# A change to a kernel

A Trainium2 kernel in raw Bass. Each change is traced through the code before it is run; then its result is given, and at the end why.

## The inputs

From the reference program:

~~~python
kernel_name = 'mk_seq_postln_d1_jaxref_r4_d74a36'
~~~

The reference program's inputs, by name, type and shape:

~~~text
L0_attn_x: float32 [4, 2048, 256]
L0_attn_W1q: float32 [256, 256]
L0_attn_b1q: float32 [256]
L0_attn_W2q: float32 [256, 256]
L0_attn_b2q: float32 [256]
L0_attn_W1k: float32 [256, 256]
L0_attn_b1k: float32 [256]
L0_attn_W2k: float32 [256, 256]
L0_attn_b2k: float32 [256]
L0_attn_W1v: float32 [256, 256]
L0_attn_b1v: float32 [256]
L0_attn_W2v: float32 [256, 256]
L0_attn_b2v: float32 [256]
L0_attn_ln_w: float32 [256]
L0_attn_ln_b: float32 [256]
L0_ffn_ln_gamma: float32 [256]
L0_ffn_ln_beta: float32 [256]
L0_ffn_mu: float32 [256, 16, 16]
L0_ffn_scale: float32 [1]
L0_ffn_w1: float32 [16, 256, 64]
L0_ffn_b1: float32 [16, 64]
L0_ffn_w2: float32 [16, 64, 256]
L0_ffn_b2: float32 [16, 256]
~~~

## The kernel

This version passes the check below. Parts that the changes do not touch are left out, as marked.

~~~python
from contextlib import ExitStack
import concourse.bass as bass
from concourse import mybir
F32 = mybir.dt.float32
F32R = mybir.dt.float32r
ALU = mybir.AluOpType
ACT = mybir.ActivationFunctionType
P = 128
GT = 4
LN_EPS = 1e-5
NORM_EPS = 1e-12
BANK = 512
QUAD, FOUR = 32, 4
def build(nc, x, xT, W1q, b1q, W2qT_b, W1k, b1k, W2kT_b, W1v, b1v, W2v, b2v, ln_w, ln_b,
          gamma, beta, mu, scale, w1, b1, w2, b2, out):
    B, T, D = x.shape
# ... lines 17 to 19 left out
    KB = D // P
    SB = ES // P
    TILES = B * T // P
    GROUPS = TILES // GT
    GB = GROUPS // B
# ... lines 25 to 30 left out
    out_t = out.rearrange("b (t p) d -> p (b t) d", p=P)
    top = ExitStack()
    with top:
# ... lines 34 to 38 left out
        with nc.sbuf_tensor("ET_hi", [P, GROUPS, SB * GT, P], F32R) as place:
            ET_hi = place
        x1_all = sb("x1_all", [P, TILES, D])
# ... lines 42 to 50 left out
        xn = [xn_all[:, q * GT * (D + 1):(q + 1) * GT * (D + 1)].rearrange("p (t d) -> p t d", t=GT)
# ... lines 52 to 86 left out
        PAIRS = E // 2
# ... lines 88 to 109 left out
        def take_statistics(dve, a, r):
            dve.wait_ge(chunk_done, GT * a + 2 * r + 2)
            nc.vector.bn_stats(st_o[:, r, :], out_pair(r).rearrange("p t d -> p d t")).then_inc(o_stats, 1)
        def take_deviation(dve, a, r):
            dve.wait_ge(o_stats, 2 * a + r + 1)
            nc.vector.tensor_scalar(ve_o[:, 2 * r:2 * r + 2],
                                    st_o[:, r, :].rearrange("p (t s) -> p t s", s=3)[:, :, 2],
                                    1.0 / D, LN_EPS * SCORE_DIV2, ALU.mult, ALU.add).then_inc(o_ve, 1)
        def weight_out(a, c):
            mean = st_o[:, c // 2, 3 * (c % 2) + 1:3 * (c % 2) + 2]
            nc.vector.scalar_tensor_tensor(out=out_tile(c), in0=out_tile(c), scalar=mean, in1=lnw_rows[:, :],
                                           op0=ALU.subtract, op1=ALU.mult).then_inc(o_weighted, 1)
        def add_out(dve, a, c):
# ... lines 123 to 127 left out
            nc.vector.scalar_tensor_tensor(out=z, in0=out_tile(c), scalar=rs_o[:, c:c + 1], in1=z,
                                           op0=ALU.mult, op1=ALU.add).then_inc(z_ready, 1)
# ... lines 130 to 135 left out
        def invert_o(pool, a, r):
            pool.wait_ge(o_ve, 2 * a + r + 1)
            pair = slice(2 * r, 2 * r + 2)
            pool.tensor_tensor(rs_o[:, pair], ve_o[:, pair], minus_half[:, pair], ALU.pow).then_inc(o_rs, 1)
        def pair_moments(st):
            return st.rearrange("p r (t s) -> p (r t) s", s=3)
        def z_deviation(dve, a, p):
# ... lines 143 to 145 left out
            nc.vector.tensor_scalar(ve_z[:, p, :], pair_moments(st_z[:, p, :, :])[:, :, 2], 1.0 / D, LN_EPS,
                                    ALU.mult, ALU.add).then_inc(z_ve, 1)
# ... lines 148 to 152 left out
        def apply_z(act, a, p, tiles):
            act.wait_ge(z_shift, a + 1)
            for t in tiles:
                xt = x1_all[:, bass.ds(GT * a + t, 1), :].rearrange("p o d -> p (o d)")
                nc.scalar.activation(xt, xt, ACT.Identity, scale=r_z[:, p, t:t + 1],
                                     bias=nm_z[:, p, t:t + 1]).then_inc(x1_ready, 1)
# ... lines 159 to 161 left out
        def invert_x1(pool, a, p):
            pool.wait_ge(z_rs, a + 1)
            pool.tensor_tensor(vinv[:, :], r_z[:, p, :], r_z[:, p, :], ALU.mult).then_inc(z_vinv, 1)
            pool.wait_ge(z_vinv, a + 1)
            pool.tensor_tensor(var_x1[:, :], var_z[:, p, :], vinv[:, :], ALU.mult).then_inc(x1_var, 1)
            pool.wait_ge(x1_var, a + 1)
            pool.tensor_tensor(ve_x1[:, :], var_x1[:, :], eps_cols[:, :], ALU.add).then_inc(x1_ve, 1)
# ... lines 169 to 171 left out
        def scale_tokens(k, q):
            for t in range(GT):
                tile = GT * k + t
                nc.vector.scalar_tensor_tensor(
                    out=xn[q][:, t, 0:D], in0=x1_all[:, bass.ds(tile, 1), :].rearrange("p o d -> p (o d)"),
                    scalar=r2_all[:, bass.ds(tile, 1)], in1=g_rows[:, :],
                    op0=ALU.mult, op1=ALU.mult).then_inc(tok_scaled, 1)
        def add_beta(engine, k, q):
            if k == 1:
                engine.wait_ge(tok_weighted, 1)
            else:
                engine.wait_ge(tok_scaled, GT if k == 0 else GT * k)
            engine.tensor_tensor(xn[q][:, :, 0:D], xn[q][:, :, 0:D],
                               b_rows[:, :].unsqueeze(1).to_broadcast([P, GT, D]), ALU.add).then_inc(xn_ready, 1)
# ... lines 186 to 191 left out
        def floor_norms(dve, k, q):
            dve.wait_ge(n2_ready, GT * k + GT + 1)
            nc.vector.tensor_scalar(n2_low[:, q, :], n2[:, q, :], NORM_EPS ** 2, None, ALU.max
                                    ).then_inc(n2_floored, 1)
# ... lines 196 to 198 left out
        def turn_xn(pe, k, q):
# ... lines 200 to 202 left out
            for kb in range(KB):
                for t in range(GT):
                    last = nc.tensor.transpose(xnT_ps[kb][:, t * P:(t + 1) * P],
                                               xn[q][:, t, kb * P:(kb + 1) * P], ident[:, :])
            last.then_inc(xnT_done, 1)
        def round_xnT(act, k, q):
# ... lines 209 to 216 stand in the diff
        with ExitStack() as attn:
            def asb(name, shape, dt=F32):
                return sb(name, shape, dt, attn)
# ... lines 220 to 222 left out
            staged = x1_all[:, TILES - 16:TILES, :].rearrange("p t d -> p (t d)")
# ... lines 224 to 347 left out
            K_SLOT, V_SLOT = 0, 3
# ... lines 349 to 352 left out
            tail_hi = [state_hi, h_hi[:, K_SLOT, :, 0:D], h_hi[:, K_SLOT, :, D:2 * D], h_hi[:, V_SLOT, :, 0:D]]
            tail_lo = [state_lo, h_lo[:, K_SLOT, :, 0:D], h_lo[:, K_SLOT, :, D:2 * D], h_lo[:, V_SLOT, :, 0:D]]
# ... lines 355 to 368 left out
            def _(sp):
                def load_x(g):
                    sp.dma_start(x1_all[:, bass.ds(g * GT, GT), :], x_t[:, bass.ds(g * GT, GT), :]).then_inc(x_loaded, 16)
# ... lines 372 to 417 left out
            def _(pool):
# ... lines 419 to 436 left out
                def add_ln_b(g, pairs=range(2)):
# ... lines 438 to 440 left out
                    for r in pairs:
                        xp = x1_all[:, bass.ds(g * GT + 2 * r, 2), :]
                        pool.tensor_tensor(xp, xp, lnb_rows[:, :].unsqueeze(1).to_broadcast([P, 2, D]),
                                           ALU.add).then_inc(xb_ready, 1)
# ... lines 445 to 448 left out
                def split_ktok(g, m):
                    pool.wait_ge(ktok_rounded, 2 * g + m + 1)
                    pair = slice(2 * m, 2 * m + 2)
                    pool.tensor_tensor(ktok_lo[:, pair, :], k_tok[:, pair, 0:D], ktok_hi[:, pair, :].bitcast(F32),
                                       ALU.subtract).then_inc(ktok_split, 1)
                def split_v(g, m):
                    pool.wait_ge(v_rounded, 2 * g + m + 1)
                    pair = slice(2 * m, 2 * m + 2)
                    pool.tensor_tensor(v_lo[:, pair, :], v_tok[:, pair, :], v_hi[:, pair, :].bitcast(F32),
                                       ALU.subtract).then_inc(v_split, 1)
                def split_vsum(g, m):
                    pool.wait_ge(vsum_rounded, 2 * g + m + 1)
                    pair = slice(2 * m, 2 * m + 2)
# ... lines 462 to 466 left out
                def scale_mu():
                    pool.wait_ge(mu_copied, 1)
                    pool.tensor_tensor(mu_unit[:, :, :], mu_in[:, :, :],
                                       mu_rows_sb.unsqueeze(1).to_broadcast([P, KB, ES]), ALU.mult
# ... lines 471 to 475 left out
                def weight_tokens(q):
                    pool.wait_ge(tok_divided, GT)
                    pool.tensor_tensor(xn[q][:, :, 0:D], xn[q][:, :, 0:D],
                                       g_rows[:, :].unsqueeze(1).to_broadcast([P, GT, D]), ALU.mult
                                       ).then_inc(tok_weighted, 1)
# ... lines 481 to 488 stand in the diff
                        split_vsum(a, 0)
                    if attend and settle:
                        invert_z(pool, a - 1, j % 2)
                        invert_x1(pool, a - 1, j % 2)
                    if attend and not settle:
# ... lines 494 to 498 left out
                    if attend and settle:
# ... lines 500 to 530 left out
            def _(act):
# ... lines 532 to 535 left out
                def bias(n, m):
# ... lines 537 to 546 left out
                def hidden(g, j, n, m):
# ... lines 548 to 552 left out
                    nc.scalar.activation(exact, ps, ACT.Gelu, bias=bias(n, m)).then_inc(h_rounded, 1)
# ... lines 554 to 557 left out
                def round_ktok(g):
# ... lines 559 to 561 left out
                    for m in range(2):
                        pair = slice(2 * m, 2 * m + 2)
                        nc.scalar.copy(ktok_hi[:, pair, :], k_tok[:, pair, 0:D]).then_inc(ktok_rounded, 1)
                def round_vsum(g, m):
                    act.wait_ge(v_summed, GT * g + 2 * m + 1)
                    pair = slice(2 * m, 2 * m + 2)
                    nc.scalar.copy(vsum_hi[:, pair, :], v_sum[:, pair, :]).then_inc(vsum_rounded, 1)
                def round_v(g, m):
                    act.wait_ge(v_biased, 2 * g + m + 1)
                    pair = slice(2 * m, 2 * m + 2)
                    nc.scalar.copy(v_hi[:, pair, :], v_tok[:, pair, :]).then_inc(v_rounded, 1)
# ... lines 573 to 576 left out
                def round_state(ba, i, to=state_hi):
                    act.wait_ge(state_updated, CB * ba + i)
                    nc.scalar.copy(to[:, :, :], state_halves).then_inc(state_rounded, 1)
                def divide_tokens(k, q, tiles):
# ... lines 581 to 583 left out
                    for t in tiles:
                        tile = GT * k + t
                        nc.scalar.activation(xn[q][:, t, 0:D], x1_all[:, tile, :], ACT.Copy,
                                             scale=r2_all[:, tile:tile + 1]).then_inc(tok_divided, 1)
# ... lines 588 to 592 left out
                def mu_factors():
                    act.wait_ge(mu_rs, 1)
                    nc.scalar.activation(mu_fac[:, :], mu_inv[:, :], ACT.Copy, scale=scale_col[:, :]).then_inc(mu_scaled, 1)
                    act.wait_ge(mu_scaled, 1)
                    for sblk in range(SB):
                        nc.scalar.activation(mu_diag[:, sblk, :], ident[:, :], ACT.Copy,
                                             scale=mu_fac[:, sblk:sblk + 1]).then_inc(mu_spread, 1)
# ... lines 600 to 609 left out
                def body(g, j, ba, attend=True, project=True, settle=True, more=True):
# ... lines 611 to 629 left out
                    def follow(c):
                        i = GT * ja + c
                        if i + 1 < TB:
                            round_state(ba, i + 1)
# ... lines 634 to 637 left out
                    if attend and not settle:
                        mu_factors()
                        copy_mu_rows()
                    if attend:
                        round_masked(a)
# ... lines 643 to 650 stand in the diff
                    if attend:
                        round_vsum(a, 1)
                    hidden(g, j, WV1, 0)
                    if attend:
                        follow(1)
# ... lines 656 to 660 left out
                    if attend:
                        follow(2)
                        if settle and more:
# ... lines 664 to 683 left out
            def _(pe):
# ... lines 685 to 771 left out
                def scores(a, chunks):
                    if chunks[0] == 0:
                        if not (isinstance(a, int) and a == 0):
                            pe.wait_ge(masked_split, a)
                        pe.wait_ge(h_rounded, 6 * a + 4)
                    for c in chunks:
                        if c % 2 == 0:
                            pe.wait_ge(kT_moved[c // 2], 16 * FOUR * a + 16 * FOUR)
                        toks = slice(c * P, (c + 1) * P)
                        for kb in range(KB):
                            last = nc.tensor.matmul(scores_ps[:, toks], kT[:, c // 2, kb, c % 2, :], hq[:, kb, toks],
                                                    start=(kb == 0), stop=(kb == KB - 1))
                    if chunks[-1] == GT - 1:
                        last.then_inc(scores_done, 1)
                def read_state(ba, i, c, p, start, stop, hi=state_hi, lo=state_lo):
                    pe.wait_ge(state_split, CB * ba + i)
                    if c == 0:
                        pe.wait_ge(hkq_split, 4 * (GB * ba + i // GT) + 4)
                    toks = slice(c * P, (c + 1) * P)
                    for kb in range(KB):
                        last = split3(out_tile(c), (h_hi[:, p, kb, toks], h_lo[:, p, kb, toks]),
                                      (hi[:, kb, :], lo[:, kb, :]), start and kb == 0, stop and kb == KB - 1, shared=True)
                    return last
# ... lines 795 to 811 left out
                def carry(a, c, start):
                    pe.wait_ge(vsum_split, 2 * a + c // 2 + 1)
                    if isinstance(a, int) and a == 0 and c == 1:
                        pe.wait_ge(ones_rounded, 1)
                    nc.tensor.matmul(out_tile(c), ones_r[:, :], vsum_hi[:, c, :], start=start, stop=False,
                                     skip_group_check=True)
                    nc.tensor.matmul(out_tile(c), ones_r[:, :], vsum_lo[:, c, :], start=False, stop=False,
                                     skip_group_check=True)
                def chunk(a, ja, ba, c, p, updated=False):
# ... lines 821 to 831 left out
                    else:
                        attend_chunk(a, c, True, False)
                        carry(a, c, False)
                        last = read_state(ba, i, c, p, False, True)
# ... lines 836 to 838 left out
                def last_chunks(a, ja, ba, p):
                    i = GT * ja
                    def update(c):
                        pe.wait_ge(state_split, CB * ba + i + c)
                        update_state(a, c, False)
# ... lines 844 to 852 stand in the diff
                    scores(a, (0, 1))
                    update(0)
                    scores(a, (2, 3))
# ... lines 856 to 890 left out
                def body(g, j, ba, attend=True, project=True, settle=True, more=True):
# ... lines 892 to 904 left out
                    if opening:
                        scores(a, (0, 1))
                    elif attend:
                        scores(a, range(GT))
                    if not attend:
# ... lines 910 to 917 stand in the diff
                    if opening:
                        update_state(a, 0, True)
                    elif attend:
                        chunk(a, ja, ba, 0, p)
                    hidden(g, j, WV1, 0)
                    if opening:
                        chunk(a, ja, ba, 0, p, updated=True)
                    if attend:
                        chunk(a, ja, ba, 1, p)
# ... lines 927 to 945 left out
            def _(dve):
# ... lines 947 to 952 left out
                def bias(n, m):
# ... lines 954 to 972 left out
                def spread_b2k():
                    dve.wait_ge(fold_loaded, 16 * 2)
                    for kb in range(KB):
                        nc.vector.tensor_scalar(b2k_wide[:, kb, :], ones[:, :], w2k_in[:, kb, D:D + 1], None,
                                                ALU.mult).then_inc(b2k_spread, 1)
# ... lines 978 to 996 left out
                def bias_v(g, j, m):
# ... lines 998 to 1000 left out
                    nc.vector.tensor_tensor(v_tok[:, 2 * m:2 * m + 2, :],
                                            job_bank(j, V2[m])[:, :].rearrange("p (t d) -> p t d", t=2),
                                            b2v_rows[:, :].unsqueeze(1).to_broadcast([P, 2, D]),
                                            ALU.add).then_inc(v_biased, 1)
# ... lines 1005 to 1018 left out
                def close_sum(g, j):
                    if j < GB - 1:
                        dve.wait_ge(v_summed, GT * g + GT - 1)
                        dve.wait_ge(vsum_split, 2 * g + 1)
                        nc.vector.scalar_tensor_tensor(out=v_sum[:, 0, :], in0=v_tok[:, GT - 1, :],
                                                       scalar=k_tok[:, GT - 1, D:D + 1], in1=v_sum[:, GT - 1, :],
                                                       op0=ALU.mult, op1=ALU.add).then_inc(v_summed, 1)
# ... lines 1026 to 1036 left out
                def split_state(ba, i, hi=state_hi, lo=state_lo):
                    dve.wait_ge(state_rounded, CB * ba + i)
# ... lines 1039 to 1044 left out
                def exponent_shift():
                    dve.wait_ge(moe_loaded, 16 * 6)
                    nc.vector.tensor_scalar(shift[:, :], scale_col[:, :], -1.0, None, ALU.mult).then_inc(scale_neg, 1)
                    dve.wait_ge(scale_neg, 1)
                    nc.vector.tensor_tensor(shift[:, :], shift[:, :], scale_col[:, :], ALU.min).then_inc(shift_ready, 1)
                def body(g, j, ba, attend=True, project=True, settle=True, more=True):
                    a, ja = g - 1, (j - 1) % GB
                    p = ja % 2
                    def follow(c):
                        i = GT * ja + c + 1
                        if i < TB:
                            split_state(ba, i)
# ... lines 1057 to 1062 left out
                    if attend:
                        split_masked(a)
                    if attend:
                        sum_v(a, ja, 1)
# ... lines 1067 to 1077 stand in the diff
                        exponent_shift()
                    if attend:
                        if settle:
                            shift_z(dve, a - 1, 1 - p)
                        pair_statistics(dve, a, 0)
                        follow(1)
# ... lines 1084 to 1123 left out
                        z_statistics(a, p, 1)
                        z_deviation(dve, a, p)
                def last_body(a, ba):
# ... lines 1127 to 1132 stand in the diff
                    tail_state(2)
                    sum_v(a, ja, 2)
# ... lines 1135 to 1143 stand in the diff
                split_first_x()
                dve.wait_ge(masks_ready, 1)
                spread_b2k()
# ... lines 1147 to 1151 left out
                body(1, 1, 0, settle=False)
                with dve.Fori(0, B - 1) as b:
# ... lines 1154 to 1166 left out
        with ExitStack() as moe:
            def msb(name, shape, dt=F32):
                return sb(name, shape, dt, moe)
            def msem(name):
                return sem(name, moe)
            with nc.sbuf_tensor("ET_lo", [P, GROUPS, SB * GT, P], F32R) as place:
# ... lines 1173 to 1175 left out
            rinv = msb("rinv", [P, TILES])
            blank = msb("blank", [P, 12])
            with nc.sbuf_tensor("x1_over_xnT", [P, 2, GT, D], F32) as place:
# ... lines 1179 to 1183 left out
            SPLIT = (1, 2, 3)
            FIRST = GB * SPLIT[0]
            SPLIT_GROUPS = range(FIRST, GB * SPLIT[-1] + GB)
            AGAIN = 2 * GB
            x1_spill = nc.dram_tensor("x1_spill", [len(SPLIT_GROUPS), P, GT, D], F32, kind="Internal").ap()
            x1_again = [e_turn[0][:, :, :, :, :].rearrange("p f s t c -> p (f s t c)"),
# ... lines 1190 to 1193 left out
            x1_again = {FIRST + n: place.rearrange("p (t d) -> p t d", d=D) for n, place in enumerate(x1_again)}
            x1_spilled = [msem(f"x1_spilled{i}") for i in range(2)]
            x1_reloaded = [msem(f"x1_reloaded{i}") for i in range(2)]
            e_rounded = msem("e_rounded")
            e_split = msem("e_split")
            so_split = msem("so_split")
# ... lines 1200 to 1205 left out
            with nc.sbuf_tensor("so_hi", [P, B, SB, D], F32R) as place:
                so_hi = place
            w1_sb = msb("w1_sb", [P, KB, E, H])
            w1_loaded = msem("w1_loaded")
            w2_loaded = msem("w2_loaded")
            ones_set = msem("ones_set")
            logits_done = msem("logits_done")
            e_ready = msem("e_ready")
            e_turned = msem("e_turned")
            e_moved = [msem(f"e_moved{i}") for i in range(2)]
            tile_folded = msem("tile_folded")
            half_folded = msem("half_folded")
            rinv_ready = msem("rinv_ready")
            colinv_ready = msem("colinv_ready")
            slot_in_ready = msem("slot_in_ready")
            slot_in_turned = msem("slot_in_turned")
            slot_inT_ready = msem("slot_inT_ready")
# ... lines 1223 to 1228 left out
            hs_block = [hs.rearrange("p r (b e s) -> p r b e s", b=B, e=2)[w * H:(w + 1) * H, :, :, w, :]
                        for w in range(2)]
            hs_blank = [hs.rearrange("p r (b e s) -> p r b e s", b=B, e=2)[w * H:(w + 1) * H, :, :, 1 - w, :]
                        for w in range(2)]
            hs_blanked = msem("hs_blanked")
# ... lines 1234 to 1236 left out
            hs_done = msem("hs_done")
            hs_biased = msem("hs_biased")
            hs_ready = msem("hs_ready")
            soT_done = msem("soT_done")
            soT_ready = msem("soT_ready")
# ... lines 1242 to 1252 stand in the diff
            y_added = msem("y_added")
            y_stats = msem("y_stats")
# ... lines 1255 to 1266 stand in the diff
                for kb in range(KB):
                    sp.dma_start(w1_sb[:, kb, :, :], w1[:, kb * P:(kb + 1) * P, :].rearrange("e p h -> p e h")
                                 ).then_inc(w1_loaded, 16)
                def exchange_e(g):
                    sp.wait_ge(e_turned, GT * g + 2 * GT)
                    for j in range(FOUR):
                        quad = slice(QUAD * j, QUAD * j + QUAD)
# ... lines 1274 to 1276 left out
                def spill_x1(g):
# ... lines 1278 to 1281 left out
                    sp.dma_start(x1_spill[n], x1_all[:, GT * g:GT * g + GT, :]).then_inc(x1_spilled[n % 2], 16)
                def reload_x1(g):
# ... lines 1284 to 1294 left out
                    sp.dma_start(x1_again[g], x1_spill[n]).then_inc(x1_reloaded[n % 2], 16)
                for g in range(GROUPS):
                    if g + GB - 1 in SPLIT_GROUPS:
# ... lines 1298 to 1304 left out
                for g in range(FIRST, AGAIN):
                    reload_x1(g)
                for k in range(LAST):
# ... lines 1308 to 1324 stand in the diff
                    pool.wait_ge(e_rounded, g - FIRST + 1)
                    exact = ET_all[:, g, :, :]
                    pool.tensor_tensor(ET_lo[:, g, :, :], exact, ET_hi[:, g, :, :].bitcast(F32), ALU.subtract
                                       ).then_inc(e_split, 1)
                def route(b, last):
                    for q in range(GB):
# ... lines 1331 to 1335 left out
                        if not (last and q >= GB - 3):
                            add_beta(pool, GB * b + q + 3, (q + 3) % GB)
                        if GB * b + q - 2 in SPLIT_GROUPS and not (last and q == GB - 1):
                            split_e(GB * b + q - 2)
                        if b == 0 and q == 0:
                            xp = x1_all[:, GT * (GROUPS - 1) + 2:GT * GROUPS, :]
                            pool.tensor_tensor(xp, xp, lnb_rows[:, :].unsqueeze(1).to_broadcast([P, 2, D]),
                                               ALU.add).then_inc(xb_ready, 1)
# ... lines 1344 to 1353 left out
                for b in range(1, B - 1):
                    route(b, last=False)
                route(B - 1, last=True)
# ... lines 1357 to 1360 left out
                    pool.memset(hs_blank[w], 0.0).then_inc(hs_blanked, 1)
                pool.wait_ge(hs_blanked, 2)
                for g in range(GROUPS - GB + 1, GROUPS):
# ... lines 1364 to 1381 stand in the diff
                    tiles = slice(2 * pair, 2 * pair + 2)
# ... lines 1383 to 1390 stand in the diff
            def _(act):
                def exps(b, t):
                    q = t // GT % GB
# ... lines 1394 to 1396 left out
                    nc.scalar.activation(e_tok[:, t % 4, :], log_ps[t % 2][:, 0:ES], ACT.Exp, bias=shift[:, :],
                                         scale=xinv[:, q, t % GT:t % GT + 1],
# ... lines 1399 to 1441 left out
                route(B - 1, last=True)
                for half in range(2):
# ... lines 1444 to 1446 left out
                    pairs = slice(half * PAIRS // 2, (half + 1) * PAIRS // 2)
                    nc.scalar.activation(hs[:, pairs, :], hs[:, pairs, :], ACT.Gelu).then_inc(hs_ready, 1)
                round_e(GROUPS - 1)
                for n in range(4):
                    act.wait_ge(so_done, n + 1)
                    nc.scalar.copy(so_hi[:, n, :, :] if n in SPLIT else so[:, n, :, :], so_ps[n][:, :].rearrange("p (s d) -> p s d", s=SB)
# ... lines 1453 to 1482 stand in the diff
                def logits(b, t):
                    q = t // GT % GB
                    toks = slice((t % GT) * P, (t % GT + 1) * P)
                    if t % GT == 0:
# ... lines 1487 to 1536 left out
                for r in range(PAIRS):
                    pe.wait_ge(slot_inT_ready, SB * B + 1 + r // 4)
# ... lines 1539 to 1555 left out
                for n in range(B):
                    pe.wait_ge(soT_ready, 3 * B + n + 1)
# ... lines 1558 to 1565 left out
                for k in range(GROUPS):
                    for t in range(GT):
                        if k == 0:
                            pe.wait_ge(so_ready, t + 1)
                        if k > 1 and t < SUMMED:
                            pe.wait_ge(y_summed, SUMMED * (k - 2) + t + 1)
# ... lines 1572 to 1591 left out
            def _(dve):
# ... lines 1593 to 1641 left out
                def normalise_slots(b):
                    if b < B - 1:
                        dve.wait_ge(tile_folded, TB * b + 2 * TB)
                    for s in range(SB):
# ... lines 1646 to 1651 left out
                        nc.vector.tensor_scalar(slot_in[:, s, :], fold_ps(b)[s][:, 0:D], colinv[:, s:s + 1], None,
                                                ALU.mult).then_inc(slot_in_ready, 1)
                    nc.vector.reciprocal(rinv[:, bass.ds(TB * b, TB)], rsum[:, bass.ds(TB * b, TB)]
                                         ).then_inc(rinv_ready, 1)
# ... lines 1656 to 1669 left out
                for half in range(2):
                    dve.wait_ge(hs_done, half + 1)
                    pairs = slice(half * PAIRS // 2, (half + 1) * PAIRS // 2)
                    for w in range(2):
                        rows = slice(w * H, (w + 1) * H)
                        ps = bank[2 + half][rows, :].rearrange("p (r b e s) -> p r b e s", b=B, e=2, s=S)
                        nc.vector.tensor_tensor(hs_block[w][:, pairs, :, :], ps[:, :, :, w, :],
                                                b1T[rows, pairs].unsqueeze(2).unsqueeze(3).to_broadcast(
                                                    [H, PAIRS // 2, B, S]), ALU.add).then_inc(hs_biased, 1)
                for half in range(2):
                    for db in range(KB):
                        dve.wait_ge(soT_done, KB * half + db + 1)
                        eh = slice(half * E // 2, (half + 1) * E // 2)
                        for n in range(B):
                            nc.vector.tensor_tensor(
                                soT[:, db, n, half * P:(half + 1) * P].rearrange("p (r e s) -> p r e s", e=2, s=S),
                                bank[(4, 0)[db] + half][:, :].rearrange("p (r n e s) -> p r n e s", n=B, e=2, s=S
                                                                        )[:, :, n, :, :],
                                b2T[:, db, eh].rearrange("p (r e) -> p r e", e=2).unsqueeze(3
                                    ).to_broadcast([P, PAIRS // 2, 2, S]), ALU.add).then_inc(soT_ready, 1)
                for n in SO_ORDER:
                    dve.wait_ge(so_ready, n + 1)
# ... lines 1692 to 1768 stand in the diff
_NAMES = ["L0_attn_" + n for n in _INS[:15]] + ["L0_ffn_" + n for n in _INS[15:]]
def kernel(**inputs):
    import numpy as _np
# ... lines 1772 to 1791 left out
~~~

## The check

Each version is built for the chip and then run in the instruction-level simulator with its race detector on. The run must end, and the outputs must be finite and agree with the reference within bounds. A version can fail by a data race, a semaphore race, a deadlock, NaN or inf, wrong values, a read of memory that it has not written, or a refusal by the build. The simulator fills memory that was never written with NaN and refuses most reads of bytes that still belong to an earlier tile.

## Change 1, to the kernel above

~~~diff
--- before.py
+++ after.py
@@ -209,8 +209,8 @@
             act.wait_ge(xnT_done, k + 1)
             for kb in range(KB):
                 nc.scalar.copy(xnT_hi[q % 2][:, kb, :], xnT_ps[kb][:, :]).then_inc(xnT_rounded, 1)
-        def split_xnT(dve, k, q):
-            for kb in range(KB):
+        def split_xnT(dve, k, q, halves=range(KB)):
+            for kb in halves:
                 dve.wait_ge(xnT_rounded, KB * k + kb + 1)
                 nc.vector.tensor_tensor(xnT_lo[q % 2][:, kb, :], xnT_ps[kb][:, :],
                                         xnT_hi[q % 2][:, kb, :].bitcast(F32), ALU.subtract).then_inc(xnT_split, 1)
@@ -481,8 +481,8 @@
                 def body(g, j, ba, attend=True, project=True, settle=True, more=True):
                     a = g - 1
                     if not project:
+                        add_beta(pool, 1, 1)
                         split_vsum(a, 1)
-                        add_beta(pool, 1, 1)
                         invert_norms(pool, 0, 0, minus_half[:, :])
                         return
                     if attend:
@@ -643,8 +643,10 @@
                     else:
                         round_m()
                     hidden(g, j, WQ1, 0)
+                    if attend and not settle:
+                        follow(0)
                     hidden(g, j, WQ1, 1)
-                    if attend:
+                    if attend and settle:
                         follow(0)
                     if attend and not settle:
                         round_mu()
@@ -844,9 +846,9 @@
                     def read(c):
                         if c % 2 == 0:
                             pe.wait_ge(z_ready, GT * a + c + 2)
-                        carry(a, c, c % 2 == 0)
-                        read_state(ba, i + c, c, p, False, False, tail_hi[c], tail_lo[c])
+                        read_state(ba, i + c, c, p, c % 2 == 0, False, tail_hi[c], tail_lo[c])
                     def attend(c):
+                        carry(a, c, False)
                         attend_chunk(a, c, False, True).then_inc(chunk_done, 1)
                     pe.wait_ge(k_biased, GT * a + GT)
                     turn_xn(pe, 0, 0)
@@ -910,8 +912,8 @@
                         fold_weights()
                     hidden(g, j, WQ1, 0)
                     if opening:
+                        scores(a, (2, 3))
                         spread_mu_factors()
-                        scores(a, (2, 3))
                     hidden(g, j, WQ1, 1)
                     if opening:
                         pe.wait_ge(mu_copied, 1)
@@ -1067,11 +1069,14 @@
                         sum_v(a, ja, 2)
                     if not attend:
                         split_m()
+                    if attend and not settle:
+                        follow(0)
                     split_h(g, j, WQ1, 0)
                     if not more:
                         scale_tokens(0, 0)
                     if attend:
-                        follow(0)
+                        if settle:
+                            follow(0)
                         close_sum(a, ja)
                     split_h(g, j, WQ1, 1)
                     if not attend:
@@ -1127,6 +1132,7 @@
                     ja, p = (GB - 1), (GB - 1) % 2
                     def tail_state(c):
                         split_state(ba, GT * ja + c, tail_hi[c], tail_lo[c])
+                    floor_norms(dve, 0, 0)
                     tail_state(1)
                     mask_scores(a)
                     sum_v(a, ja, 1)
@@ -1135,9 +1141,9 @@
                     split_masked(a)
                     add_out(dve, a - 1, 2)
                     add_out(dve, a - 1, 3)
+                    split_xnT(dve, 0, 0, (0,))
                     tail_state(3)
-                    floor_norms(dve, 0, 0)
-                    split_xnT(dve, 0, 0)
+                    split_xnT(dve, 0, 0, (1,))
                     dve.wait_ge(v_split, 2 * GROUPS)
                     scale_tokens(2, 2)
                 split_weight(WK1)
@@ -1242,11 +1248,15 @@
             so_ps = [bank[n] for n in (6, 7, 2, 3)]
             so_done = msem("so_done")
             so_ready = msem("so_ready")
-            y = xn
+            y = {k: x1_again[k] if k in SPLIT_GROUPS else x1_all[:, GT * k:GT * k + GT, :] for k in range(GROUPS)}
+            scaled = [xn[q][:, GT - 1, 0:D] for q in range(GB)]
             st_y = msb("st_y", [P, 2, 2, 6])
             ve_y = msb("ve_y", [P, 2, GT])
             rs_y = msb("rs_y", [P, 2, GT])
             nm_y = msb("nm_y", [P, 2, GT])
+            drift_y = msb("drift_y", [P, 2, GT])
+            minus_one = msb("minus_one", [P, GT])
+            minus_set = msem("minus_set")
             mixed = msem("mixed")
             y_summed = msem("y_summed")
             mix_scaled = msem("mix_scaled")
@@ -1255,12 +1265,14 @@
             y_ve = msem("y_ve")
             y_rs = msem("y_rs")
             y_shift = msem("y_shift")
+            y_drift = msem("y_drift")
             y_normed = msem("y_normed")
             stored = [msem(f"stored{q}") for q in range(GB)]
             mix_ps = [bank[0:4], bank[4:8]]
             SUMMED = GT - 1
             LAST = GROUPS - 1
             last_normed = msem("last_normed")
+            last_stored = msem("last_stored")
             block = moe.enter_context(nc.Block())
             @block.sync
             def _(sp):
@@ -1308,17 +1320,21 @@
                     if k + AGAIN in SPLIT_GROUPS:
                         reload_x1(k + AGAIN)
                     sp.wait_ge(y_normed, GT * k + GT)
-                    sp.dma_start(out_t[:, GT * k:GT * k + GT, :], y[k % GB][:, :, 0:D]).then_inc(stored[k % GB], 16)
-                sp.wait_ge(last_normed, 3)
-                sp.dma_start(out_t[:, GT * LAST + 2:GT * LAST + 4, :], y[LAST % GB][:, 2:4, 0:D]
-                             ).then_inc(stored[LAST % GB], 16)
+                    if k >= GB:
+                        sp.wait_ge(stored[k % GB], 16 * (k // GB))
+                    sp.dma_start(out_t[:, GT * k:GT * k + GT, :], y[k]).then_inc(stored[k % GB], 16)
+                sp.wait_ge(last_normed, GT)
+                sp.dma_start(out_t[:, GT * LAST + 2:GT * LAST + 4, :], y[LAST][:, 2:4, :]
+                             ).then_inc(last_stored, 16)
+                sp.wait_ge(last_stored, 16)
                 for q in range(GB):
-                    sp.wait_ge(stored[q], 16 * B + (16 if q == LAST % GB else 0))
+                    sp.wait_ge(stored[q], 16 * B)
             @block.gpsimd
             def _(pool):
                 for n, (starts, at) in enumerate(((e_ready, 2), (tile_folded, TB), (e_turned, GT),
                                                   (slot_inT_ready, SB))):
                     pool.memset(blank[:, n:n + 1], 0.0).then_inc(starts, at)
+                pool.memset(minus_one[:, :], -1.0).then_inc(minus_set, 1)
                 for q in range(GB):
                     pool.memset(xn[q][:, :, D:D + 1], 1.0).then_inc(ones_set, 1)
                 def split_e(g):
@@ -1364,18 +1380,26 @@
                     split_e(g)
                 def add_residual(k):
                     pool.wait_ge(mix_scaled, k + 1)
-                    if k > 0:
-                        pool.wait_ge(y_shift, k)
-                    yk = y[k % GB][:, SUMMED, 0:D]
-                    x1 = x1_all[:, GT * k + SUMMED, :]
                     if k in SPLIT_GROUPS:
                         pool.wait_ge(x1_reloaded[(k - FIRST) % 2], 16 * ((k - FIRST) // 2 + 1))
-                        x1 = x1_again[k][:, SUMMED, :]
-                    pool.tensor_tensor(yk, yk, x1, ALU.add).then_inc(y_added, 1)
+                    pool.tensor_tensor(y[k][:, SUMMED, :], scaled[k % GB], y[k][:, SUMMED, :], ALU.add
+                                       ).then_inc(y_added, 1)
                 def invert_deviation(k):
+                    if k > 1:
+                        pool.wait_ge(y_normed, GT * (k - 1))
                     pool.wait_ge(y_ve, k + 1)
                     pool.tensor_tensor(rs_y[:, k % 2, :], ve_y[:, k % 2, :], minus_half[:, :], ALU.pow
                                        ).then_inc(y_rs, 1)
+                def shift_y(k):
+                    if k == 0:
+                        pool.wait_ge(minus_set, 1)
+                    pool.tensor_tensor(drift_y[:, k % 2, :],
+                                       st_y[:, k % 2, :, :].rearrange("p r (t s) -> p (r t) s", s=3)[:, :, 1],
+                                       minus_one[:, :], ALU.mult).then_inc(y_drift, 1)
+                    pool.wait_ge(y_rs, k + 1)
+                    pool.wait_ge(y_drift, k + 1)
+                    pool.tensor_tensor(nm_y[:, k % 2, :], drift_y[:, k % 2, :], rs_y[:, k % 2, :], ALU.mult
+                                       ).then_inc(y_shift, 1)
                 def invert_pair_deviation(pair):
                     pool.wait_ge(y_normed, GT * (LAST - 1))
                     pool.wait_ge(y_ve, LAST + pair + 1)
@@ -1383,8 +1407,13 @@
                     pool.tensor_tensor(rs_y[:, LAST % 2, tiles], ve_y[:, LAST % 2, tiles], minus_half[:, 0:2], ALU.pow
                                        ).then_inc(y_rs, 1)
                 for k in range(LAST):
+                    if k > 0:
+                        invert_deviation(k - 1)
                     add_residual(k)
-                    invert_deviation(k)
+                    if k > 0:
+                        shift_y(k - 1)
+                invert_deviation(LAST - 1)
+                shift_y(LAST - 1)
                 for pair in range(2):
                     invert_pair_deviation(pair)
             @block.scalar
@@ -1453,30 +1482,28 @@
                                    ).then_inc(so_ready, 1)
                 def scale_mix(k):
                     if k >= GB:
-                        act.wait_ge(stored[k % GB], 16 * (k // GB))
+                        act.wait_ge(y_added, k - GB + 1)
                     act.wait_ge(mixed, GT * k + SUMMED + 1)
                     tile = GT * k + SUMMED
-                    nc.scalar.activation(y[k % GB][:, SUMMED, 0:D], mix_ps[k % 2][SUMMED][:, 0:D], ACT.Copy,
+                    nc.scalar.activation(scaled[k % GB], mix_ps[k % 2][SUMMED][:, 0:D], ACT.Copy,
                                          scale=rinv[:, tile:tile + 1]).then_inc(mix_scaled, 1)
-                def norm_y(k):
+                def norm_y(k, tiles):
                     act.wait_ge(y_shift, k + 1)
-                    for t in range(GT):
-                        yt = y[k % GB][:, t, 0:D]
+                    for t in tiles:
+                        yt = y[k][:, t, :]
                         nc.scalar.activation(yt, yt, ACT.Identity, scale=rs_y[:, k % 2, t:t + 1],
                                              bias=nm_y[:, k % 2, t:t + 1]).then_inc(y_normed, 1)
                 act.wait_ge(rinv_ready, B)
                 for k in range(LAST):
                     scale_mix(k)
+                    if k > 1:
+                        norm_y(k - 2, (2, 3))
                     if k > 0:
-                        norm_y(k - 1)
-                norm_y(LAST - 1)
-                act.wait_ge(y_shift, LAST + 1)
-                yt = y[LAST % GB][:, 1, 0:D]
-                nc.scalar.activation(yt, yt, ACT.Identity, scale=rs_y[:, LAST % 2, 1:2],
-                                     bias=nm_y[:, LAST % 2, 1:2]).then_inc(y_normed, 1)
-                act.wait_ge(last_normed, 1)
-                act.wait_ge(y_normed, GT * LAST + 1)
-                act.dma_start(out_t[:, GT * LAST:GT * LAST + 2, :], y[LAST % GB][:, 0:2, 0:D]
+                        norm_y(k - 1, (0, 1))
+                norm_y(LAST - 2, (2, 3))
+                norm_y(LAST - 1, range(GT))
+                act.wait_ge(last_normed, 2)
+                act.dma_start(out_t[:, GT * LAST:GT * LAST + 2, :], y[LAST][:, 0:2, :]
                               ).then_inc(stored[LAST % GB], 16)
             @block.tensor
             def _(pe):
@@ -1692,77 +1719,62 @@
                     nc.vector.tensor_tensor(so_lo[n - SPLIT[0]],
                                             so_ps[n][:, :].rearrange("p (s d) -> p s d", s=SB),
                                             so_hi[:, n, :, :].bitcast(F32), ALU.subtract).then_inc(so_split, 1)
-                def sum_y(k, tiles=range(SUMMED)):
-                    if k >= GB:
-                        dve.wait_ge(stored[k % GB], 16 * (k // GB))
+                def sum_y(k, tiles):
                     if k in SPLIT_GROUPS:
                         dve.wait_ge(x1_reloaded[(k - FIRST) % 2], 16 * ((k - FIRST) // 2 + 1))
                     for t in tiles:
                         tile = GT * k + t
                         dve.wait_ge(mixed, tile + 1)
                         nc.vector.scalar_tensor_tensor(
-                            out=y[k % GB][:, t, 0:D], in0=mix_ps[k % 2][t][:, 0:D], scalar=rinv[:, tile:tile + 1],
-                            in1=x1_again[k][:, t, :] if k in SPLIT_GROUPS else x1_all[:, tile, :],
-                            op0=ALU.mult, op1=ALU.add).then_inc(y_summed, 1)
-                def y_statistics(k):
-                    for pair in range(2):
-                        dve.wait_ge(y_summed, SUMMED * k + 2 + pair)
-                        if pair == 1:
-                            if k == LAST - 1:
-                                sum_y(LAST, (0,))
-                            dve.wait_ge(y_added, k + 1)
-                        nc.vector.bn_stats(st_y[:, k % 2, pair, :],
-                                           y[k % GB][:, 2 * pair:2 * pair + 2, 0:D].rearrange("p t d -> p d t")
-                                           ).then_inc(y_stats, 1)
+                            out=y[k][:, t, :], in0=mix_ps[k % 2][t][:, 0:D], scalar=rinv[:, tile:tile + 1],
+                            in1=y[k][:, t, :], op0=ALU.mult, op1=ALU.add).then_inc(y_summed, 1)
+                def moments(k, pairs):
+                    return st_y[:, k % 2, pairs, :].rearrange("p r (t s) -> p (r t) s", s=3)
+                def y_pair_statistics(k, pair):
+                    dve.wait_ge(y_summed, SUMMED * k + 2 * pair + (1 if pair == 1 and k < LAST else 2))
+                    if pair == 1 and k < LAST:
+                        dve.wait_ge(y_added, k + 1)
+                    if pair == 0 and k > 1:
+                        dve.wait_ge(y_shift, k - 1)
+                    nc.vector.bn_stats(st_y[:, k % 2, pair, :],
+                                       y[k][:, 2 * pair:2 * pair + 2, :].rearrange("p t d -> p d t")
+                                       ).then_inc(y_stats, 1)
+                def deviation(k):
                     dve.wait_ge(y_stats, 2 * k + 2)
-                    nc.vector.tensor_scalar(ve_y[:, k % 2, :],
-                                            st_y[:, k % 2, :, :].rearrange("p r (t s) -> p (r t) s", s=3)[:, :, 2],
-                                            1.0 / D, LN_EPS, ALU.mult, ALU.add).then_inc(y_ve, 1)
-                def shift_y(k):
-                    dve.wait_ge(y_rs, k + 1)
-                    nc.vector.scalar_tensor_tensor(
-                        out=nm_y[:, k % 2, :],
-                        in0=st_y[:, k % 2, :, :].rearrange("p r (t s) -> p (r t) s", s=3)[:, :, 1], scalar=-1.0,
-                        in1=rs_y[:, k % 2, :], op0=ALU.mult, op1=ALU.mult).then_inc(y_shift, 1)
-                dve.wait_ge(rinv_ready, B)
-                def pair_statistics_y(pair):
-                    st = st_y[:, LAST % 2, pair, :]
-                    dve.wait_ge(y_summed, SUMMED * LAST + 2 * pair + 2)
-                    nc.vector.bn_stats(st, y[LAST % GB][:, 2 * pair:2 * pair + 2, 0:D].rearrange("p t d -> p d t")
-                                       ).then_inc(y_stats, 1)
+                    st = moments(k, slice(0, 2))
+                    nc.vector.tensor_scalar(ve_y[:, k % 2, :], st[:, :, 2], 1.0 / D, LN_EPS, ALU.mult, ALU.add
+                                            ).then_inc(y_ve, 1)
+                def pair_deviation(pair):
                     dve.wait_ge(y_stats, 2 * LAST + pair + 1)
                     nc.vector.tensor_scalar(ve_y[:, LAST % 2, 2 * pair:2 * pair + 2],
-                                            st.rearrange("p (t s) -> p t s", s=3)[:, :, 2],
+                                            moments(LAST, slice(pair, pair + 1))[:, :, 2],
                                             1.0 / D, LN_EPS, ALU.mult, ALU.add).then_inc(y_ve, 1)
-                def shift_pair_y(pair):
-                    dve.wait_ge(y_rs, LAST + pair + 1)
-                    tiles = slice(2 * pair, 2 * pair + 2)
-                    nc.vector.scalar_tensor_tensor(
-                        out=nm_y[:, LAST % 2, tiles],
-                        in0=st_y[:, LAST % 2, pair, :].rearrange("p (t s) -> p t s", s=3)[:, :, 1], scalar=-1.0,
-                        in1=rs_y[:, LAST % 2, tiles], op0=ALU.mult, op1=ALU.mult).then_inc(y_shift, 1)
                 def norm_last_y(t):
                     pair = t // 2
                     dve.wait_ge(y_rs, LAST + pair + 1)
-                    yt = y[LAST % GB][:, t, 0:D]
+                    yt = y[LAST][:, t, :]
                     mean = st_y[:, LAST % 2, pair, 3 * (t % 2) + 1:3 * (t % 2) + 2]
                     nc.vector.tensor_scalar(yt, yt, mean, rs_y[:, LAST % 2, t:t + 1],
                                             ALU.subtract, ALU.mult).then_inc(last_normed, 1)
+                dve.wait_ge(rinv_ready, B)
                 for k in range(LAST):
-                    sum_y(k)
+                    sum_y(k, (0,))
                     if k > 0:
-                        shift_y(k - 1)
-                    y_statistics(k)
+                        y_pair_statistics(k - 1, 1)
+                        deviation(k - 1)
+                    sum_y(k, (1, 2))
+                    y_pair_statistics(k, 0)
+                sum_y(LAST, (0,))
+                y_pair_statistics(LAST - 1, 1)
+                deviation(LAST - 1)
                 sum_y(LAST, (1,))
-                pair_statistics_y(0)
-                sum_y(LAST, (2,))
-                shift_y(LAST - 1)
-                sum_y(LAST, (3,))
-                pair_statistics_y(1)
-                shift_pair_y(0)
-                norm_last_y(0)
-                norm_last_y(2)
-                norm_last_y(3)
+                y_pair_statistics(LAST, 0)
+                pair_deviation(0)
+                sum_y(LAST, (2, 3))
+                y_pair_statistics(LAST, 1)
+                pair_deviation(1)
+                for t in range(GT):
+                    norm_last_y(t)
         return nc
 _INS = ["x", "W1q", "b1q", "W2q", "b2q", "W1k", "b1k", "W2k", "b2k", "W1v", "b1v", "W2v", "b2v", "ln_w", "ln_b",
         "ln_gamma", "ln_beta", "mu", "scale", "w1", "b1", "w2", "b2"]
~~~

### Trace

1. Hunks in order.
 - `split_xnT` gains `halves`.
 - Pool's last attention body puts `add_beta(pool, 1, 1)` before `split_vsum(a, 1)`.
 - Act's opening body runs `follow(0)` between WQ1 halves.
 - PE `last_chunks`: `carry` moves from `read` to `attend`, and the start flag moves to `read_state`.
 - PE opening: `scores(a, (2, 3))` goes before `spread_mu_factors`.
 - DVE opening: `follow(0)` goes before `split_h(WQ1, 0)`.
 - DVE tail: `floor_norms` comes earlier and `split_xnT` is cut in two.
 - MoE: `y` becomes `x1_all` or `x1_again` in place. New are `scaled`, `drift_y`, `minus_one` and the semaphores `minus_set`, `y_drift`, `last_stored`.
 - SP waits on `stored` before reusing it, and final counts change.
 - Pool takes over `shift_y`; act splits `norm_y`; DVE interleaves sums and statistics.

2. `split_xnT(dve, 0, 0, (0,))` waits `xnT_rounded` 1 and `(1,)` waits 2. Each half runs once, in order, so `xnT_split` gets the same count.

3. Does starting the bank in `read_state` lose sums? For c=0, `start and kb == 0` is true on the first product and false after. For c=1 it is false. `carry(a, c, False)` then adds. The Trainium skill's PSUM page says a start clears the bits of the whole bank over the written quadrants. Chunk 0 is the first writer of its pair's bank and c=1 starts nothing. The `z_ready` wait still precedes the first write, and `carry` keeps its `vsum_split` wait. This closes, given that `shared=True` (body left out) handles one start per bank as in other calls.

4. Can the early `follow(0)` deadlock? Act waits for `state_updated` 1, which comes from PE `update_state(a, 0, True)`. PE does WQ1 0, scores, mu factors, WQ1 1, the `mu_copied` wait, then the update. Act has run `mu_factors()`, `copy_mu_rows()` and `hidden(WQ1, 0)` before `follow(0)`. The remaining need is the PSUM bank for WQ1 1 before DVE splits WQ1 0; the bank map is left out. No printed line closes a cycle.

5. `scores(a, (2, 3))` waits only for `kT_moved[1]`; the `h_rounded` wait belongs to chunk 0, already issued on PE. `add_beta(pool, 1, 1)` waits for `tok_weighted`, which pool itself raises; its call site is left out.

6. MoE numbers: D=256 follows from `B, T, D = x.shape` and the shape of `L0_attn_x`, and KB=2 from `KB = D // P`. B=4 follows from the four `so_ps`. `FIRST = GB`, GROUPS = 4·GB, LAST = 4·GB−1. GB=4 is used for illustration: LAST=15.

7. Who writes `y[k]` before its first read? For k=0..3 it is `x1_all`; from 4 on it is `x1_again[k]`, filled by the reload. `sum_y` and `add_residual` both wait for `x1_reloaded`. Each tile is then updated in place by one engine: tiles 0..2 by DVE, tile 3 by pool from `scaled`. Where reload places lie, and their waits, is left out.

8. `scaled[k % GB]` at k=4 waits `y_added` 1, so pool's read of group 0 is done. Slice `0:D` avoids the ones column. Operands on pool are all SBUF, so the no-PSUM rule holds.

9. DVE counts: after k=14 `y_summed` is 45. `sum_y(15,(0,))` makes 46. Pair 1 of 14 waits 45 and `y_added` 15. Pair 0 of LAST waits 47, reached by tile 1. Pair 1 waits 49, reached by tiles 2 and 3. For k=0 pair 0 waits 2, pair 1 waits 3; middle k=7 waits 23 and 24. All are reachable.

10. Slot reuse: `y_pair_statistics(k, 0)` waits `y_shift` k−1, so pool has read `st_y` and `ve_y` of k−2. `invert_deviation(k)` waits `y_normed` 4(k−1), meaning group k−2 is finished by act, hence `rs_y` and `nm_y` are free. Act's order k−2 (2,3), then k−1 (0,1), keeps that count cumulative. `drift_y` has `y_drift`; `minus_one` has `minus_set`. Pool at k=7 waits `y_normed` 20 inside `invert_deviation(6)`, which act raises in its iteration 6. No cycle.

11. Last group: `norm_last_y` gives `last_normed` 1..4. Act's DMA waits 2 and reads tiles 0:2; SP waits 4 and reads 2:4. Data is ordered.

12. Now `stored[3]`. Its increments: SP stores of k=3, 7, 11, each 16, and act's store of LAST, 16. Its waits, all on SP: 16 before store 7, 32 before store 11, and 64 at the end. The final 64 requires all four. Can the 32 be met by another set? It needs k=3, k=7; alternatively k=3 and act's.

13. What orders act's DMA after SP's wait for 32? Removed waits: `act.wait_ge(stored[k % GB], ...)` in `scale_mix` and `dve.wait_ge(stored[k % GB], ...)` in `sum_y`. The latter, at k=15, held DVE until `stored[3]` was 48, so `last_normed` came after all three stores. Now act waits `y_added`, `mixed`, `y_shift` and `last_normed` 2. None comes from SP's stores.

14. Is there another chain from SP? DVE's LAST sum waits `x1_reloaded` for group 15, issued by SP at k=7 before its `y_normed` wait and before `stored[3]` is waited for 16. The wait for 32 at k=11 comes later in SP's program, and nothing waits on SP after that. SP can lag at k=7 while all compute finishes, and act's 16 can arrive beside store 7's. The DMA page adds that two DMAs in flight on one semaphore fill each other's count. So the wait for 32 can be met by different increments.

15. `last_stored` removes only SP's second LAST store from the shared semaphore; act's stays on `stored[LAST % GB]`. The earlier code had SP and act both raising it, but its only later wait needed the full total; the intermediate waits on SP are new.

16. Weighing: arithmetic, counts and slot reuse hold. The opening reorder and the reload places depend on left-out lines. The printed defect is the unordered act increment against SP's intermediate `stored[3]` waits. It is a matter of ordering, not of the usual timing, so values would likely be right. The forecast is that the race detector reports a semaphore race.

Verdict before the run: it fails with a semaphore race (chance of passing: 36 in 100).

### Result

The version failed with a semaphore race.

~~~text
SemaphoreRace: Activation (I-5401) increments semaphore 240:stored3 from 48 to 64 and is not ordered after SP (I-4440)'s wait for it >= 32, which can be met by SP (I-4428) (incremented it to 32) and also by this update: on hardware the wait may pass after either.
~~~

## Trying a fix

Steps 12 to 15 found this fault: SP's wait for `stored3` >= 32 before store 11 can count Activation's final 16. That store needs another semaphore; `last_stored`, waited only at its total of 32, serves. `stored[LAST % GB]` then ends at 48.

~~~diff
--- before.py
+++ after.py
@@ -1327,7 +1327,7 @@
                 sp.dma_start(out_t[:, GT * LAST + 2:GT * LAST + 4, :], y[LAST][:, 2:4, :]
                              ).then_inc(last_stored, 16)
-                sp.wait_ge(last_stored, 16)
+                sp.wait_ge(last_stored, 32)
                 for q in range(GB):
-                    sp.wait_ge(stored[q], 16 * B)
+                    sp.wait_ge(stored[q], 16 * (B - 1 if q == LAST % GB else B))
             @block.gpsimd
             def _(pool):
@@ -1505,5 +1505,5 @@
                 act.wait_ge(last_normed, 2)
                 act.dma_start(out_t[:, GT * LAST:GT * LAST + 2, :], y[LAST][:, 0:2, :]
-                              ).then_inc(stored[LAST % GB], 16)
+                              ).then_inc(last_stored, 16)
             @block.tensor
             def _(pe):
~~~

Every `stored` semaphore is now raised by SP's stores alone, each issued after the wait for the one before. `last_stored` gets 16 from SP and 16 from Activation, and its single wait needs both, so neither order matters. The final counts are 64, 64, 64 and 48 for four batches. The remaining risk is a fault that the first message hid, likeliest in the reload places or their left-out waits now that `y` is written in place. Chance of passing: 84 in 100.

The patched version passed the check.

The pass confirms that the checker finds no ambiguous wait once both stores of group 15 raise `last_stored` and their one wait asks for 32. The patch cures the fault and adds no wait. The forecast's hidden fault in the left-out reload lines was a guess, and none showed. The patched version was not run on a chip.

## Why change 1 failed

An increment that a wait did not count is safe when it is ordered after the wait, or after the increments that the wait counted. The message gives the rule's failing case; the DMA page of the Trainium skill supports it, since DMAs in flight on one semaphore can fill each other's count.

Before the change, DVE's `stored` wait in `sum_y` gave that order: act's last increment came after `last_normed`, and so after all three SP stores.

On a chip an early pass at k=11 would only issue store 11 sooner. Its data is held by `y_normed`, no reload follows, and the final 64 still needs all four stores. Only the checker objects (not run).

The trace in hindsight. The forecast was right. Steps 12 to 14 decided it: the three SP stores, the wait for 32, and the deleted DVE wait for 48. That wait is read from the diff; the message does not name it.

Step 7 is false for the last group in "Each tile is then updated in place by one engine: tiles 0..2 by DVE, tile 3 by pool": `sum_y(LAST, (2, 3))` makes DVE write tile 3 of group 15.

The counts in steps 9, 10 and 13 recount correctly. The illustrative GB=4 in step 6 is now confirmed by `stored3`; its D=256 is not needed.

Steps 3, 4, 5 and 7 rest partly on left-out lines. The patched version keeps those edits and passes, which settles those doubts for the checker, though no run tested one of these hunks alone.

To carry over. When a change adds, moves or deletes waits on a semaphore that more than one instruction increments, list every intermediate wait and check that each increment able to meet it is one it means to count, or is ordered after the wait or after the increments that it counts. A correct final total does not cover the intermediate waits.
